# Selective state-space scan followed by a routed ternary feed-forward layer

A Trainium2 kernel in raw Bass, and a series of changes to it. Each change is traced through the code, then its result is given.

The kernel normalises the tokens, projects them, and runs a selective scan as 64 turns, one per batch, channel half and state. The vector queue scans, the pool queue multiplies by C rows, the PE queue sums the products into `yacc` in PSUM, and the sync queue streams B and C rows through small rings. During the turns, expert masks pass through four `mask_sb` slots and are transposed into `wT`. After routing, tokens are scattered into `xs` by expert, reloaded into `xs_sb`, transposed in quads, multiplied with their tile's expert weights, scaled, and scattered to the output. Explicit semaphores order everything between queues: each ring slot has a count for being filled and a count for being released.

## The inputs

The reference program's inputs, by name, type and shape:

~~~text
L0_attn_x: float32 [2, 1024, 256]
L0_attn_W_xproj: float32 [96, 256]
L0_attn_W_dt: float32 [256, 64]
L0_attn_b_dt: float32 [256]
L0_attn_A_log: float32 [256, 16]
L0_attn_D: float32 [256]
L0_ffn_weight: float32 [256, 256]
L0_ffn_scale: float32 [256]
L0_ffn_expert_masks: float32 [32, 256, 256]
L0_ffn_router_w: float32 [32, 256]
~~~

## The kernel

This version passes the check below. Parts that the changes do not touch are left out, as marked.

~~~python
import concourse.bass as bass
from concourse import mybir
from contextlib import ExitStack
P = 128
B, L, D = 2, 1024, 256
R, N = 64, 16
E = 32
T = B * L
TB = T // P
LB = L // P
DH = D // P
HC = 512
LH = L // HC
M = 64
TILES = 64
SLOTS = TILES * M
BLOCKS = SLOTS // P
QUADS = TILES // 4
LOADS = QUADS // 2
ROW = 2 * D + 2
RING = 4
POOL_STATES = (2, 5, 8, 11, 14)
GROUPS = B * DH
TURNS = GROUPS * N
MASK_FROM = N + 4
SPAN = 2 * D + 2 - D
SKIP = 2 * T
EPS = 1e-5
C_ID, C_TRI, C_ONE, C_RE, C_TILE, C_GO, C_TOK, C_END = 0, 128, 256, 384, 416, 480, 992, 1008
def selective_scan_then_routed_ternary_ffn(nc, x, w_xproj, w_dt, b_dt, a_log, d_skip,
# ... lines 31 to 33 left out
    ALU, ACT, AX = mybir.AluOpType, mybir.ActivationFunctionType, mybir.AxisListType
    xs = nc.dram_tensor("sorted_tokens", (SLOTS, ROW), fp32, kind="Internal").ap()
    bc_rows = nc.dram_tensor("bc_rows", (B, 2 * N, L), fp32, kind="Internal").ap()
    ctx = ExitStack()
    with ctx:
        def sb(name, shape, dt=fp32):
            return ctx.enter_context(nc.sbuf_tensor(name, shape, dt))
        def sem(name):
            return ctx.enter_context(nc.semaphore(name))
# ... lines 43 to 80 left out
        rt = sb("rt", [P, TB])
        rstd = sb("rstd", [P, TB])
        shift = sb("shift", [P, TB])
        dA = sb("dA", [P, RING, L])
        xs_sb = sb("xs_sb", [P, 4, 4, ROW])
        h_and_prod = xs_sb[:, :, :, :].rearrange("p s t c -> p (s t c)")
        h = h_and_prod[:, 0:RING * L].rearrange("p (a l) -> p a l", a=RING)
        prod = h_and_prod[:, RING * L:2 * RING * L].rearrange("p (a l) -> p a l", a=RING)
        cb = sb("cb", [P, RING, L])
        route = cb[:, 2:4, :]
        mask_sb = sb("mask_sb", [P, 4, DH, D])
        mask_upper = mask_sb[:, :, :, :].bitcast(bf16).rearrange("p j h (i w) -> p j h i w", w=2)[:, :, :, :, 1]
        wT = sb("wT", [P, E, DH, D], fp16)
        flat = "p a l -> p (a l)"
        before = prod[:, :, :].rearrange(flat)
        wx_nat = before[0:96, 1024:1024 + D]
        wd_nat = before[:, 1536:1536 + DH * R].rearrange("p (h r) -> p h r", h=DH)
        early = wT[:, :, :, :].rearrange("p e h o -> p (e h o)").bitcast(fp32)
        zb = early[:, 0:4 * HC].rearrange("p (q c) -> p q c", q=4)
        soft = early[:, 4 * HC:8 * HC].rearrange("p (q c) -> p q c", q=4)
        bc_rest = early[:, 8 * HC:10 * HC].rearrange("p (c n) -> p c n", c=LH)
# ... lines 102 to 127 left out
        bank = ctx.enter_context(nc.psum_tensor("bank", [P, 8, HC], fp32))
# ... lines 129 to 207 left out
        s_ex = sem("exp_ready")
        s_oh = sem("onehot_ready")
        s_inblk = sem("ranks_in_expert_ready")
        s_rank = sem("ranks_ready")
        s_pos = sem("positions_ready")
        s_te = sem("tile_experts_ready")
        s_scat = sem("scattered")
        s_xs = [sem(f"sorted_loaded{j}") for j in range(4)]
        s_xs0 = sem("first_quad_loaded")
        s_tps = sem("quad_transposed")
        s_tsb = sem("quad_evacuated")
        s_mm = sem("quad_multiplied")
        s_none = sem("no_token_found")
        s_to = sem("to_token_ready")
        s_ysb = sem("tiles_scaled")
# ... lines 223 to 227 left out
        out_v = out.rearrange("b l d -> (b l) d")
        EARLY, LATE = 3, 4
        lanes = slice(R, 96)
        PROMPT = 2
        LAG = 3
        POOLED = TB - 4
        Q4 = TB // 4
        x1_bank = (2, 3, 4, 5, 5, 2, 3, 0)
        logit_bank = (6, 7)
        upto_bank, rank_bank, te_bank = 6, 4, 5
        sign_ps = bank[:, 1, :]
        diff, cand = ([bank[:, logit_bank[half], n * LB * E:(n + 1) * LB * E].rearrange("p (t e) -> p t e", e=E)
                       for half in range(B)] for n in range(2))
        where = bank[:, rank_bank, :].rearrange("p (t e) -> p t e", e=E)
        cnt, ntile = (bank[:, logit_bank[1], LB * E + n * E:LB * E + (n + 1) * E].bitcast(i32) for n in range(2))
        pos_f = bank[:, logit_bank[1], LB * E + 2 * E:LB * E + 2 * E + TB]
        pool_turns = [k for k in range(TURNS) if k % N in POOL_STATES]
        of_pool = [sum(1 for p in pool_turns if p < k) for k in range(TURNS + 1)]
        of_dve = [k - of_pool[k] for k in range(TURNS + 1)]
        masks_done = MASK_FROM + E
        def b_buffer(k):
            half = of_pool[k] % 2
            if k < masks_done:
                return yT[:, 1, half, :]
            return mask_sb[:, 2 * half:2 * half + 2, :, :].rearrange("p j h i -> p (j h i)")
        ROUTER_AT, CENTRE_AT, SIGNS_AT = MASK_FROM, MASK_FROM + 2, MASK_FROM + 4
        LOGITS_AT = {2 * N + 8 + t: t for t in range(LB)}
        HALF_LOGITS_AT = {3 * N + 8 + t: t for t in range(LB)}
        SOFT_AT = {1: 2, 4: 3, 11: 4, 13: 5, 15: 6, 17: 7}
        DELTA_AT = {2: 2, 5: 3, 12: 4, 14: 5, 16: 6, 18: 7}
        COPY_AT = {k + 1: m for k, m in DELTA_AT.items()}
        PROJECT_AT = {7: 0, 9: 1}
        HIGH_AT = {8: 0, 10: 1}
        MIDDLE_AT = {11: 0, 13: 1}
# ... lines 262 to 264 left out
        def _(sp):
            for q in range(4):
                sp.dma_start(x_sb[:, 4 * q:4 * q + 4, :], x_v[:, q // 2, 4 * (q % 2):4 * (q % 2) + 4, :]).then_inc(s_x[q], 16)
            sp.dma_start(w_nat[:, :, :], weight.rearrange("(h p) i -> p h i", p=P)).then_inc(s_late, 16)
            sp.dma_start(rw_nat[:, :], router_w).then_inc(s_late, 16)
            sp.dma_start(dsk[:, :], d_skip.rearrange("(h p) -> p h", p=P),
                         allow_slow_non_contiguous=True).then_inc(s_late, 16)
            sp.dma_start(scale_bc[:, :], scale.partition_broadcast(P)).then_inc(s_late, 16)
            def write_bc(b):
                sp.wait_ge(s_low, LH * (b + 1))
                sp.dma_start(bc_rows[b, :, :], xd[lanes, :]).then_inc(s_dump, 16)
            def load_c(k):
                b, n = k // (DH * N), k % N
                if k >= RING:
                    sp.wait_ge(s_prod, k - RING + 1)
                if k % (DH * N) == 0:
                    sp.wait_ge(s_dump, 16 * (b + 1))
                sp.dma_start(cb[:, k % RING, :], bc_rows[b, N + n, :].partition_broadcast(P)).then_inc(s_c[k % RING], 16)
            def load_b(i):
                k = pool_turns[i]
                b, n = k // (DH * N), k % N
                if i >= 2:
                    sp.wait_ge(s_scan, pool_turns[i - 2] + 1)
                if k >= masks_done:
                    sp.wait_ge(s_mps, E - 2 + 2 * (i % 2))
                sp.dma_start(b_buffer(k), bc_rows[b, n, :].partition_broadcast(P)).then_inc(s_bload[i % 2], 16)
            def write_zeros(blk):
                sp.dma_start(xs[blk * P:(blk + 1) * P, :], zero).then_inc(s_zeroed, 16)
            write_bc(0)
            load_c(0)
            load_c(1)
            if pool_turns:
                sp.wait_ge(s_xnps, 2 * DH * LH)
                load_b(0)
            load_c(2)
            load_c(3)
            if pool_turns:
                load_b(1)
            sp.wait_ge(s_zero, 1)
            for k in range(TURNS):
                for i in range(2, len(pool_turns)):
                    if k == max(pool_turns[i - 2], masks_done - 2 + 2 * (i % 2) if pool_turns[i] >= masks_done else 0):
                        load_b(i)
                if k + RING < TURNS - 1:
                    load_c(k + RING)
                if k < N:
                    write_zeros(2 * k)
                    write_zeros(2 * k + 1)
                if k == N - 4:
                    write_bc(1)
            xs_v = xs.rearrange("(g t p) c -> g p t c", t=4, p=P)
            sp.wait_ge(s_scat, 16 * TB)
            for g in range(LOADS):
                if g >= 4:
                    sp.wait_ge(s_tps, 2 * g - 6)
                    sp.wait_ge(s_fin, 4 * g - 12)
                if g == 0:
                    sp.dma_start(xs_sb[:, 0, 0:2, :], xs_v[0, :, 0:2, :]).then_inc(s_xs0, 16)
                    sp.dma_start(xs_sb[:, 0, 2:4, :], xs_v[0, :, 2:4, :]).then_inc(s_xs[0], 16)
                else:
                    sp.dma_start(xs_sb[:, g % 4, :, :], xs_v[g]).then_inc(s_xs[g % 4], 16)
        @block.gpsimd
        def _(pool):
            pool.memset(zero, 0.0).then_inc(s_zero, 1)
            pool.wait_ge(s_late, 16 * LATE)
            pool.wait_ge(s_cst, 16)
            pool.tensor_scalar(w_neg[:, :, :], w_nat[:, :, :], -0.25, None, ALU.is_lt).then_inc(s_sign, 1)
            pool.tensor_scalar(w_pos[:, :, :], w_nat[:, :, :], 0.25, None, ALU.is_gt).then_inc(s_sign, 1)
            pool.wait_ge(s_sign, 2)
            pool.tensor_tensor(w_nat[:, :, :], w_pos[:, :, :], w_neg[:, :, :], ALU.subtract).then_inc(s_wq, 1)
            for dh in range(DH):
                pool.tensor_scalar(diag_d[:, dh, :], ident, dsk[:, dh:dh + 1], None, ALU.mult).then_inc(s_diag, 1)
            pool.wait_ge(s_rstd, 2)
            for t in range(POOLED, TB):
                pool.tensor_scalar(xn[:, t, :], x_sb[:, t, :], mv[:, t, 0:1], rstd[:, t:t + 1],
                                   ALU.subtract, ALU.mult).then_inc(s_xnpool, 1)
            def bx(k):
                i, b, dh = of_pool[k], k // (DH * N), k // N % DH
                pool.wait_ge(s_bload[i % 2], 16 * (i // 2 + 1))
                pool.wait_ge(s_u, 2 if k < N else 4 if k < 2 * N else 8)
                pool.tensor_tensor(b_buffer(k), b_buffer(k), u[:, dh, b * L:(b + 1) * L], ALU.mult).then_inc(s_gbx, 1)
            def product(k):
                j = k % RING
                pool.wait_ge(s_c[j], 16 * (k // RING + 1))
                pool.wait_ge(s_scan, k + 1)
                if k >= RING:
                    pool.wait_ge(s_sum, k - 3)
                pool.tensor_tensor(prod[:, j, :], h[:, j, :], cb[:, j, :], ALU.mult).then_inc(s_prod, 1)
            def bc_subtract_high(c):
                pool.wait_ge(s_bchi, c + 1)
                pool.tensor_tensor(bc_rest[lanes, c, :], xd[lanes, c * HC:(c + 1) * HC], bc3[lanes, L + c * HC:L + (c + 1) * HC],
                                   ALU.subtract).then_inc(s_rest, 1)
                pool.wait_ge(s_rest, c + 1)
            def bc_subtract_middle(c):
                pool.wait_ge(s_bcmid, c + 1)
                pool.tensor_tensor(bc_low[lanes, c, :], bc_rest[lanes, c, :], bc_mid[lanes, c, :], ALU.subtract).then_inc(s_bclow, 1)
                pool.wait_ge(s_bclow, c + 1)
            for k in range(TURNS):
                if k + 2 in pool_turns:
                    bx(k + 2)
                if k < TURNS - 1:
                    product(k)
                if k in HIGH_AT or k in MIDDLE_AT:
                    pool.wait_ge(s_prod, k + 1)
                if k in HIGH_AT:
                    bc_subtract_high(HIGH_AT[k])
                if k in MIDDLE_AT:
                    bc_subtract_middle(MIDDLE_AT[k])
            pool.wait_ge(s_wt, E)
            pool.wait_ge(s_w2, 4)
            mine = wT[:, E - 8:E, :, :].rearrange("p e h o -> p e (h o)")
            pool.tensor_tensor(mine, mine, wqT[:, :, :].rearrange("p h o -> p (h o)").unsqueeze(1).to_broadcast([P, 8, DH * D]),
                               ALU.mult).then_inc(s_wmp, 1)
            for q in range(Q4 // 2):
                pool.wait_ge(s_hi, q + 1)
                pool.tensor_tensor(high_low[:, 4 * q:4 * q + 4, D:2 * D], xn[:, 4 * q:4 * q + 4, :],
                                   high_low[:, 4 * q:4 * q + 4, 0:D], ALU.subtract).then_inc(s_lo, 1)
            pool.wait_ge(s_lo, Q4 // 2)
            pool.wait_ge(s_zeroed, 16 * BLOCKS)
            for t in range(TB):
                if t == 0 or t == PROMPT:
                    pool.wait_ge(s_pos, 1 if t == 0 else 2)
                if t % LB == 0:
                    pool.wait_ge(s_topw, t // LB + 1)
                if t >= LB and t % 4 == 0:
                    pool.wait_ge(s_lov, t // 4 - Q4 // 2 + 1)
                pool.indirect_dma_start(xs, bass.IndirectOffsetOnAxis(ap=pos[:, t:t + 1], axis=0),
                                        rows[:, t, :], None).then_inc(s_scat, 16)
            pool.memset(xsT_tiles[:, :, :, 1, :].rearrange("p j a t -> p (j a) t"), 0.0).then_inc(s_pad, 1)
            for q in range(QUADS):
                f = q % 4
                for blk in range(2):
                    pool.wait_ge(s_fin, q * 2 + (blk + 1))
                    pool.indirect_dma_start(out_v, bass.IndirectOffsetOnAxis(ap=to_token[:, 2 * f + blk:2 * f + blk + 1], axis=0),
                                            y_sb[:, f, blk, :], None, bounds_check=T - 1, oob_is_err=False).then_inc(s_out[f], 16)
            for f in range(4):
                pool.wait_ge(s_out[f], 32 * (QUADS // 4))
        @block.scalar
        def _(act):
# ... lines 404 to 406 left out
            act.dma_start(bdt[:, :], b_dt.rearrange("(h p) -> p h", p=P),
                          allow_slow_non_contiguous=True).then_inc(s_early, 16)
            act.dma_start(alog[:, :, :], a_log.rearrange("(h p) n -> p h n", p=P)).then_inc(s_alog, 16)
            act.preload_act_table_set("natural_log_exp_and_others")
            def rstd_guess(n, blocks):
                act.wait_ge(s_ve, n)
                act.activation(lnv[:, blocks], ve[:, blocks], ACT.Ln).then_inc(s_lnv, 1)
                act.wait_ge(s_lnv, n)
                act.activation(r0[:, blocks], lnv[:, blocks], ACT.Exp, scale=-0.5).then_inc(s_r0, 1)
            def xnT_out(b, q, src):
                act.wait_ge(s_xnps, DH * LH * b + q + 1)
                dh, c = q % DH, q // DH
                act.activation(xnT[:, dh, b * L + c * HC:b * L + (c + 1) * HC], src, ACT.Copy).then_inc(s_xnsb, 1)
            def low_out(b, c, src):
                act.wait_ge(s_xd, LH * b + c + 1)
                if b:
                    act.wait_ge(s_z, DH * LH)
                    act.wait_ge(s_bc3, LH)
                    act.wait_ge(s_dump, 16)
                act.activation(xd[:, c * HC:(c + 1) * HC], src[0:96, :], ACT.Copy).then_inc(s_low, 1)
# ... lines 427 to 440 left out
            def delta_out(m):
                dh, c = m // 2 % DH, m % 2
                cols = slice(m // 4 * L + c * HC, m // 4 * L + (c + 1) * HC)
                act.wait_ge(s_u, m + 1)
                act.activation(delta[:, dh, cols], delta_ps, ACT.Copy).then_inc(s_dsb, 1)
            def bc_move(c, part):
                src = (bc_mid, bc_low)[part]
                act.activation(bc3[32 * part:32 * part + 32, L + c * HC:L + (c + 1) * HC], src[lanes, c, :],
                               ACT.Copy).then_inc(s_bc3, 1)
# ... lines 450 to 465 left out
            def load_mask(e):
                act.dma_start(mask_sb[:, e % 4, :, :], masks[e:e + 1, :, :].rearrange("e (h p) i -> p (e h) i", p=P)
                              ).then_inc(s_mask[e % 4], 16)
            def mask_out(e):
                act.wait_ge(s_mps, e + 1)
                if e + 4 < E:
                    load_mask(e + 4)
                if e == E - 4:
                    act.wait_ge(s_zeroed, 16 * BLOCKS)
                act.activation(wT[:, e, :, :].rearrange("p h o -> p (h o)"), mask_ps, ACT.Copy).then_inc(s_wt, 1)
# ... lines 476 to 486 left out
            def y_out(g, c=None):
                act.wait_ge(s_sum, N * (g + 1) if c is None else TURNS + c)
                cols = slice(0, L) if c is None else slice(c * HC, (c + 1) * HC)
                act.activation(yT[:, g // DH, g % DH, cols], yacc[:, cols], ACT.Copy).then_inc(s_yT, 1)
# ... lines 491 to 533 left out
            def x1_out(r):
                act.wait_ge(s_yps, r + 1)
                act.activation(x1[:, 2 * r:2 * r + 2, :], bank[:, x1_bank[r], :].rearrange("p (t d) -> p t d", d=D),
                               ACT.Copy).then_inc(s_x1, 1)
            def apply(t):
                act.activation(xn[:, t, :], x1[:, t, :], ACT.Identity, scale=rstd[:, t:t + 1],
                               bias=shift[:, t:t + 1]).then_inc(s_xn2, 1)
            def high_part(q):
                act.activation(high_low[:, 4 * q:4 * q + 4, 0:D], xn[:, 4 * q:4 * q + 4, :], ACT.Copy).then_inc(s_hi, 1)
            def exp_of(half):
                t = slice(half * LB, (half + 1) * LB)
                act.wait_ge(s_diffs, half + 1)
                act.activation(ex[:, t, :], ex[:, t, :], ACT.Exp).then_inc(s_ex, 1)
# ... lines 547 to 580 left out
            high_part(3)
            def quad_out(q, j, head=False):
                act.wait_ge(s_tps, q + 1)
                if not head:
                    act.wait_ge(s_mm, q - 1)
                act.activation(xsT_tiles[:, j, :, 0::2, :], bank[:, j, :].bitcast(fp16).rearrange("p (a s t) -> p a s t", s=2, t=M),
                               ACT.Copy).then_inc(s_tsb, 1)
            act.wait_ge(s_pad, 1)
            quad_out(0, 0, head=True)
            quad_out(1, 1, head=True)
            with act.Fori(1, QUADS // 2) as i:
                for j in range(2):
                    quad_out(i * 2 + j, j)
        @block.vector
        def _(dve):
            step = [0]
            def then_next(ins):
                step[0] += 1
                ins.then_inc(s_dve, 1)
                dve.wait_ge(s_dve, step[0])
            def norm_stats(blocks, src=x_sb, between=None):
                for t in range(blocks.start, blocks.stop):
                    if x_wait and t % 4 == 0:
                        dve.wait_ge(s_x[t // 4], 16)
                    last = dve.bn_stats(st[:, t, :], src[:, t, :])
# ... lines 606 to 610 left out
                then_next(last)
                dve.tensor_scalar(ve[:, blocks], mv[:, blocks, 1], EPS, None, ALU.add).then_inc(s_ve, 1)
                if between is not None:
                    between(1)
            def norm_apply(n, blocks, done, src=x_sb, apply=None):
                dve.wait_ge(s_r0, n)
                then_next(dve.tensor_tensor(rr[:, blocks], r0[:, blocks], r0[:, blocks], ALU.mult))
                then_next(dve.tensor_tensor(rt[:, blocks], rr[:, blocks], ve[:, blocks], ALU.mult))
                then_next(dve.tensor_scalar(rr[:, blocks], rt[:, blocks], -0.5, 1.5, ALU.mult, ALU.add))
                dve.tensor_tensor(rstd[:, blocks], rr[:, blocks], r0[:, blocks], ALU.mult).then_inc(s_rstd, 1)
                dve.wait_ge(s_rstd, n)
                for t in range(blocks.start, blocks.stop if apply is None else apply):
                    dve.tensor_scalar(xn[:, t, :], src[:, t, :], mv[:, t, 0:1], rstd[:, t:t + 1],
                                      ALU.subtract, ALU.mult).then_inc(done, 1)
# ... lines 625 to 642 left out
            def bc_high(c):
                dve.wait_ge(s_low, LH + c + 1)
                dve.tensor_copy(bc3[lanes, L + c * HC:L + (c + 1) * HC], xd[lanes, c * HC:(c + 1) * HC]).then_inc(s_bchi, 1)
            def bc_middle(c):
                dve.wait_ge(s_rest, c + 1)
                dve.tensor_copy(bc_mid[lanes, c, :], bc_rest[lanes, c, :]).then_inc(s_bcmid, 1)
            def delta_u(m):
                b, dh, c = m // 4, m // 2 % DH, m % 2
                cols = slice(b * L + c * HC, b * L + (c + 1) * HC)
                dve.wait_ge(s_soft, m + 1)
                to = delta[:, dh, cols] if m < 2 else delta_ps
                dve.scalar_tensor_tensor(to, zb[:, m % 4, :], 0.0, soft[:, m % 4, :] if m < 2 else to, ALU.max, ALU.add).then_inc(s_delta, 1)
                dve.wait_ge(s_delta, m + 1)
                dve.tensor_tensor(u[:, dh, cols], to, xnT[:, dh, cols], ALU.mult).then_inc(s_u, 1)
            x_wait = True
            norm_stats(slice(0, LB))
            norm_apply(1, slice(0, LB), s_xn)
            dve.wait_ge(s_cst, 16)
            then_next(dve.tensor_tensor(pick[:, :], ident[0:96, 0:32], ident[0:96, 32:64], ALU.add))
            dve.tensor_tensor(pick[:, :], pick[:, :], ident[0:96, 64:96], ALU.add).then_inc(s_pick, 1)
            dve.tensor_copy(ident_bf[:, :], ident).then_inc(s_idbf, 1)
            norm_stats(slice(LB, TB))
            norm_apply(2, slice(LB, TB), s_xn, apply=POOLED)
            dve.wait_ge(s_amul, 1)
            dve.tensor_scalar(a_neg[:, :, :], a_exp[:, :, :], -1.0, None, ALU.mult).then_inc(s_a, 1)
            bc_parts()
            for m in range(2):
                delta_u(m)
            def scan(k):
                b, dh, j = k // (DH * N), k // N % DH, k % RING
                if k in pool_turns:
                    decays, bx = b_ps[k % 2], b_buffer(k)
                    dve.wait_ge(s_gbx, of_pool[k] + 1)
                else:
                    decays, bx = dA[:, j, :], b_ps[k % 2]
                    dve.wait_ge(s_bready, of_dve[k] + 1)
                    dve.tensor_tensor(bx, bx, u[:, dh, b * L:(b + 1) * L], ALU.mult).then_inc(s_bx, 1)
                    dve.wait_ge(s_bx, of_dve[k] + 1)
                dve.wait_ge(s_da, k + 1)
                if k >= RING:
                    dve.wait_ge(s_prod, k - 3)
                dve.tensor_tensor_scan(h[:, j, :], decays, bx, 0.0, ALU.mult, ALU.add).then_inc(s_scan, 1)
            dve.wait_ge(s_u, 2)
            for k in range(TURNS):
                if k % N == 0 and k:
                    dve.wait_ge(s_u, 4 if k == N else 8)
                scan(k)
                if k in DELTA_AT:
# ... lines 691 to 693 left out
                if k in MIDDLE_AT:
                    bc_middle(MIDDLE_AT[k])
            x_wait = False
            last = TURNS - 1
            dve.wait_ge(s_crow, 1)
            dve.wait_ge(s_scan, TURNS)
            dve.wait_ge(s_sum, last - 3)
            for c in range(LH):
                cols = slice(c * HC, (c + 1) * HC)
                dve.tensor_tensor(prod[:, last % RING, cols], h[:, last % RING, cols], b_ps[(last + 1) % 2][:, cols],
                                  ALU.mult).then_inc(s_last, 1)
            def stats(half, first):
                for t in range(half * LB + first * 4, half * LB + first * 4 + 4):
                    if t % 2 == 0:
                        dve.wait_ge(s_x1, t // 2 + 1)
                    last = dve.bn_stats(st[:, t, :], x1[:, t, :])
                if first == 0:
                    return
                then_next(last)
                for t in range(half * LB, half * LB + LB):
                    last = dve.bn_aggr(mv[:, t, :], st[:, t, :])
                then_next(last)
                blocks = slice(half * LB, half * LB + LB)
                dve.tensor_scalar(ve[:, blocks], mv[:, blocks, 1], EPS, None, ALU.add).then_inc(s_ve, 1)
            def rstd_and_shift(half):
                blocks = slice(half * LB, half * LB + LB)
                dve.wait_ge(s_r0, half + 3)
                then_next(dve.tensor_tensor(rr[:, blocks], r0[:, blocks], r0[:, blocks], ALU.mult))
                then_next(dve.tensor_tensor(rt[:, blocks], rr[:, blocks], ve[:, blocks], ALU.mult))
                then_next(dve.tensor_scalar(rr[:, blocks], rt[:, blocks], -0.5, 1.5, ALU.mult, ALU.add))
                dve.tensor_tensor(rstd[:, blocks], rr[:, blocks], r0[:, blocks], ALU.mult).then_inc(s_rstd, 1)
                dve.wait_ge(s_rstd, half + 3)
                dve.scalar_tensor_tensor(shift[:, blocks], mv[:, blocks, 0], -1.0, rstd[:, blocks],
                                         ALU.mult, ALU.mult).then_inc(s_shift, 1)
            from_end = cst[:, C_RE:C_RE + E].unsqueeze(1).to_broadcast([P, LB, E])
            def largest(half):
                t = slice(half * LB, (half + 1) * LB)
                dve.wait_ge(s_logit, half + 1)
                then_next(dve.tensor_reduce(mx[:, t], diff[half], AX.X, ALU.max))
                dve.tensor_tensor(diff[half], diff[half], mx[:, t].unsqueeze(2).to_broadcast([P, LB, E]), ALU.subtract).then_inc(s_diff, 1)
            def one_hot(half):
                t = slice(half * LB, (half + 1) * LB)
                dve.wait_ge(s_diff, half + 1)
                then_next(dve.scalar_tensor_tensor(cand[half], diff[half], 0.0, from_end, ALU.is_equal, ALU.mult))
                then_next(dve.tensor_reduce(first[:, t], cand[half], AX.X, ALU.max))
                dve.tensor_tensor(oh[:, t, :], cand[half], first[:, t].unsqueeze(2).to_broadcast([P, LB, E]), ALU.is_equal).then_inc(s_oh, 1)
            def scaled(half):
                t = slice(half * LB, (half + 1) * LB)
                dve.tensor_tensor(ex[:, t, :], diff[half], rstd[:, t].unsqueeze(2).to_broadcast([P, LB, E]),
                                  ALU.mult).then_inc(s_diffs, 1)
            def weights(half):
                t = slice(half * LB, (half + 1) * LB)
                dve.wait_ge(s_ex, half + 1)
                then_next(dve.tensor_reduce(se[:, t], ex[:, t, :], AX.X, ALU.add))
                dve.reciprocal(top_w[:, t], se[:, t])
                dve.tensor_copy(token[:, t], cst[:, C_TOK + half * LB:C_TOK + (half + 1) * LB]).then_inc(s_topw, 1)
# ... lines 750 to 784 left out
            then_next(dve.tensor_scalar(past, incl[0:TILES, :], cst[0:TILES, C_TOK:C_TOK + 1], None, ALU.is_lt))
            dve.tensor_reduce(te_f, past, AX.X, ALU.add).then_inc(s_tcol, 1)
            dve.wait_ge(s_trow, 1)
            dve.tensor_scalar(te[:, :], bank[0:1, te_bank, 0:TILES], float(E - 1), None, ALU.min).then_inc(s_te, 1)
            dve.wait_ge(s_wt, E)
            dve.wait_ge(s_w2, 4)
            dve.wait_ge(s_wps, 5)
            for e in range(0, E - 8, 8):
                eight = wT[:, e:e + 8, :, :].rearrange("p e h o -> p e (h o)")
                dve.tensor_tensor(eight, eight, sign_ps.unsqueeze(1).to_broadcast([P, 8, DH * D]), ALU.mult).then_inc(s_wm, 1)
            def finish(q, s, times, sent=None):
                f, rows_of = s % 4, xs_sb[:, s // 2, 2 * (s % 2):2 * (s % 2) + 2, :]
                here = slice(2 * f, 2 * f + 2)
                dve.wait_ge(s_xs0 if s == 0 and sent is None else s_xs[s // 2], times)
                if sent is not None:
                    dve.wait_ge(s_out[f], sent)
                dve.tensor_scalar(no_token[:, here], rows_of[:, :, SPAN - 1], 0.0, float(SKIP), ALU.is_equal, ALU.mult).then_inc(s_none, 1)
                dve.wait_ge(s_mm, q + 1)
                dve.tensor_tensor(y_sb[:, f, :, :], bank[:, 2 + f, :].rearrange("p (t d) -> p t d", t=2),
                                  scale_bc[:, :].unsqueeze(1).to_broadcast([P, 2, D]), ALU.mult).then_inc(s_ysb, 1)
                dve.wait_ge(s_none, q + 1)
                dve.scalar_tensor_tensor(to_token[:, here], no_token[:, here], -1.0, rows_of[:, :, SPAN - 1],
                                         ALU.add, ALU.add).then_inc(s_to, 1)
                dve.wait_ge(s_ysb, q + 1)
                dve.wait_ge(s_to, q + 1)
                for blk in range(2):
                    dve.scalar_tensor_tensor(y_sb[:, f, blk, :], y_sb[:, f, blk, :], rows_of[:, blk, SPAN - 2:SPAN - 1],
                                             rows_of[:, blk, SPAN:SPAN + D], ALU.mult, ALU.add).then_inc(s_fin, 1)
            for s in range(8):
                finish(s, s, 16, sent=32 if s >= 4 else None)
# ... lines 815 to 818 left out
        def _(pe):
# ... lines 820 to 837 left out
            def project(b, c, dst):
                cols = slice(b * L + c * HC, b * L + (c + 1) * HC)
                pe.wait_ge(s_xnsb, DH * LH * b + DH * (c + 1))
                for dh in range(DH):
                    mm = pe.matmul(dst[0:96, :], wxT[:, dh, :], xnT[:, dh, cols], start=(dh == 0), stop=(dh == DH - 1))
                mm.then_inc(s_xd, 1)
            def delta_in(m, dst):
                b, dh, c = m // 4, m // 2 % DH, m % 2
                pe.wait_ge(s_low, LH * b + c + 1)
                pe.matmul(dst, wdT[:, dh * P:(dh + 1) * P], xd[0:R, c * HC:(c + 1) * HC], start=True, stop=True).then_inc(s_z, 1)
# ... lines 848 to 869 left out
            def b_rows(k):
                b, n = k // (DH * N), k % N
                if k >= 2:
                    pe.wait_ge(s_scan, k - 1)
                for c in range(LH):
                    cols = slice(b * L + c * HC, b * L + (c + 1) * HC)
                    mm = pe.matmul(b_ps[k % 2][:, c * HC:(c + 1) * HC], pick[:, n:n + 1].to_broadcast([96, P]),
                                   bc3[:, cols], start=True, stop=True)
                mm.then_inc(s_bready, 1)
            def turn_signs(dst):
                for ic in range(DH):
                    for oc in range(DH):
                        mm = pe.transpose(dst[:, ic * D + oc * P:ic * D + (oc + 1) * P],
                                          w_nat[:, oc, ic * P:(ic + 1) * P], ident)
                mm.then_inc(s_wps, 1)
            def turn_mask(e, j, times):
                pe.wait_ge(s_mask[j], times)
                pe.wait_ge(s_wt, e)
                for ic in range(DH):
                    for oc in range(DH):
                        mm = pe.transpose(mask_ps[:, ic * D + oc * P:ic * D + (oc + 1) * P],
                                          mask_upper[:, j, oc, ic * P:(ic + 1) * P], ident_bf[:, :])
                mm.then_inc(s_mps, 1)
            def skip_and_residual(g, t):
                b, dh = g // DH, g % DH
                cols = yacc[:, t * P:(t + 1) * P]
                pe.matmul(cols, diag_d[:, dh, :], xnT[:, dh, b * L + t * P:b * L + (t + 1) * P],
                          start=False, stop=False, skip_group_check=True)
                pe.matmul(cols, x_sb[:, b * LB + t, dh * P:(dh + 1) * P], ident,
                          start=False, stop=False, skip_group_check=True)
            def sums(k, j, first=False, last=False, apart=False):
                if k < TURNS - 1:
                    pe.wait_ge(s_prod, k + 1)
                for c in range(LH):
                    if k == TURNS - 1:
                        pe.wait_ge(s_last, c + 1)
                    mm = pe.matmul(yacc[:, c * HC:(c + 1) * HC], ident, prod[:, j, c * HC:(c + 1) * HC],
                                   start=first, stop=last, skip_group_check=True)
                    if apart and c == 0:
                        mm.then_inc(s_sum, 1)
                mm.then_inc(s_sum, 1)
            for q in range(DH):
                turn_xn(1, q, bank[:, xn_bank[q], :])
# ... lines 913 to 918 left out
            pe.wait_ge(s_xnsb, DH * LH + 3)
            def logits(half, t, dh, first):
                return pe.matmul(bank[:, logit_bank[half], t * E:(t + 1) * E], yT[:, half, dh, t * P:(t + 1) * P],
                                 rw_mid[:, dh, :], start=first, stop=(dh == DH - 1), skip_group_check=True)
            def last_c_row():
                k = TURNS - 1
                pe.wait_ge(s_scan, k)
                for c in range(LH):
                    cols = slice(L + c * HC, L + (c + 1) * HC)
                    mm = pe.matmul(b_ps[(k + 1) % 2][:, c * HC:(c + 1) * HC], pick[:, N + k % N:N + k % N + 1].to_broadcast([96, P]),
                                   bc3[:, cols], start=True, stop=True)
                mm.then_inc(s_crow, 1)
            for k in range(TURNS):
# ... lines 932 to 935 left out
                    pe.wait_ge(s_bc3, LH + 4)
                if k + 1 < TURNS and k + 1 not in pool_turns:
                    b_rows(k + 1)
                if k >= N and n == LAG:
                    pe.wait_ge(s_yT, g)
                if k >= LAG:
                    sums(k - LAG, (k - LAG) % RING, first=(n == LAG), last=(n == LAG - 1))
                if RING <= n < RING + LB:
                    skip_and_residual(g, n - RING)
                if k == 1:
                    pe.wait_ge(s_xnsb, 2 * DH * LH)
                prepare(k)
                if k == ROUTER_AT:
# ... lines 949 to 953 left out
                if k == CENTRE_AT:
                    pe.wait_ge(s_w2, 2)
                    for dh in range(DH):
                        here = rw_mid_ps[:, E * dh:E * dh + E]
# ... lines 958 to 961 left out
                if k == SIGNS_AT:
                    pe.wait_ge(s_w2, 3)
                    pe.wait_ge(s_wq, 1)
                    turn_signs(r_ps)
                if k in LOGITS_AT:
                    pe.wait_ge(s_w2, 4)
                    for dh in range(DH):
                        mm = logits(0, LOGITS_AT[k], dh, first=(dh == 0))
                    if LOGITS_AT[k] == LB - 1:
                        mm.then_inc(s_logit, 1)
                if k in HALF_LOGITS_AT:
                    pe.wait_ge(s_wt, E)
                    pe.wait_ge(s_yT, GROUPS - 1)
                    logits(1, HALF_LOGITS_AT[k], 0, first=(HALF_LOGITS_AT[k] == 0))
                if 0 <= k - MASK_FROM < E:
                    turn_mask(k - MASK_FROM, k % 4, 16 * ((k - MASK_FROM) // 4 + 1))
            def turn_x1(r):
                for t in range(2):
                    for dh in range(DH):
                        blk = 2 * r + t
                        mm = pe.transpose(bank[:, x1_bank[r], t * D + dh * P:t * D + (dh + 1) * P],
                                          yT[:, blk // LB, dh, (blk % LB) * P:(blk % LB + 1) * P], ident)
                mm.then_inc(s_yps, 1)
            sums(TURNS - 3, (TURNS - 3) % RING)
            pe.wait_ge(s_scan, TURNS)
            turn_x1(0)
            turn_x1(1)
            pe.wait_ge(s_last, LH)
            turn_x1(2)
            turn_x1(3)
            sums(TURNS - 2, (TURNS - 2) % RING)
            sums(TURNS - 1, (TURNS - 1) % RING, last=True, apart=True)
            for c in range(LH):
                pe.wait_ge(s_yT, GROUPS + c)
                for t in range(4 * c, 4 * c + 4):
                    mm = logits(1, t, 1, first=False)
            mm.then_inc(s_logit, 1)
            pe.wait_ge(s_x1, 4)
            for r in range(4, 8):
                turn_x1(r)
            def keep_clock(n, dst):
                for _ in range(n):
                    pe.matmul(dst, ident16[:, :], wqT[:, :, :].rearrange("p h o -> p (h o)"), start=True, stop=True)
# ... lines 1005 to 1007 left out
            pe.matmul(bank[:, upto_bank, :].rearrange("p (e t) -> p e t", e=E), ones_bf[:, :], oh[:, :, :].rearrange("p t e -> p e t"),
                      start=True, stop=True)
            pe.matmul(bank[:, rank_bank, :], tri_bf[:, :], oh_f, start=True, stop=True).then_inc(s_rank, 1)
            turn_signs(sign_ps)
            pe.wait_ge(s_x1, 8)
            pe.wait_ge(s_tcol, 1)
            pe.matmul(bank[0:1, te_bank, 0:TILES], te_f, ident[0:TILES, 0:TILES], start=True, stop=True).then_inc(s_trow, 1)
            pe.wait_ge(s_te, 1)
            pe.wait_ge(s_scat, 16 * TB)
            keep_clock(8, bank[:, 5, :])
            pe.wait_ge(s_wm, E // 8 - 1)
            pe.wait_ge(s_wmp, 1)
            def turn(q, s, times, head=False):
                j = s % 2
                pe.wait_ge(s_xs0 if s == 0 and head else s_xs[s // 2], times)
                if not head:
                    pe.wait_ge(s_tsb, q - 1)
                tps = bank[:, j, :].bitcast(fp16)
                parts = xs_sb[:, s // 2, 2 * (s % 2):2 * (s % 2) + 2, 0:D].bitcast(fp16)
                for blk in range(2):
                    for part in range(4):
                        at = (4 * blk + part) * P
                        mm = pe.transpose(tps[:, at:at + P], parts[:, blk, part * P:(part + 1) * P], ident16[:, :])
                mm.then_inc(s_tps, 1)
            def experts_of(q):
                _, experts = nc.values_load_multi_w_load_instructions(
                    te[0:1, bass.ds(q * 4, 4)], engines=[mybir.EngineType.PE], min_val=0, max_val=E - 1,
                    skip_runtime_bounds_check_because="VectorE takes the minimum with E - 1, and a count is not negative")
                return experts
            def multiply(q, f, experts, head=False):
                pe.wait_ge(s_tsb, q + 1)
                if not head:
                    pe.wait_ge(s_ysb, q - 3)
                for tile in range(4):
                    blk, odd = tile // 2, tile % 2
                    for part in range(4):
                        mm = pe.matmul(bank[:, 2 + f, blk * D:(blk + 1) * D],
                                       xsT[:, f % 2, blk, part, odd * M:odd * M + P],
                                       wT[:, bass.ds(experts[tile], 1), part % 2, :].rearrange("p e o -> p (e o)"),
                                       start=(odd == 0 and part == 0), stop=(odd == 1 and part == 3))
                mm.then_inc(s_mm, 1)
            experts = [experts_of(q) for q in range(2)]
            for s in range(8):
                turn(s, s, 16, head=(s < 2))
                if s:
                    multiply(s - 1, (s - 1) % 4, experts[(s - 1) % 2], head=(s < 5))
                    experts[(s - 1) % 2] = experts_of(s + 1)
            with pe.Fori(1, QUADS // 8) as i:
                for s in range(8):
                    turn(i * 8 + s, s, i * 16 + 16)
                    multiply(i * 8 + (s - 1), (s - 1) % 4, experts_of(i * 8 + (s - 1)))
            multiply(QUADS - 1, 3, experts_of(QUADS - 1))
_INS = ['L0_attn_x', 'L0_attn_W_xproj', 'L0_attn_W_dt', 'L0_attn_b_dt', 'L0_attn_A_log', 'L0_attn_D',
# ... lines 1061 to 1072 left out
def kernel(**inputs):
# ... lines 1074 to 1079 left out
    for name in _INS + ["constants"]:
        a = _constants() if name == "constants" else _np.ascontiguousarray(inputs[name])
        arrays[f"in_{name}_dram"] = a
        args.append(nc.dram_tensor(f"in_{name}_dram", a.shape, _mybir.dt.from_np(a.dtype), kind="ExternalInput").ap())
    args.append(nc.dram_tensor("out_0_dram", (B, L, D), _mybir.dt.float32, kind="ExternalOutput").ap())
# ... lines 1085 to 1088 left out
~~~

## The check

Each version is built for the chip and then run in the instruction-level simulator with its race detector on. The run must end, and the outputs must be finite and agree with the reference within bounds. A version can fail by a data race (a PSUM bank conflict among them), a semaphore race, a deadlock, NaN or inf, wrong values, a read of memory that it has not written, or a refusal by the build. The simulator fills memory that was never written with NaN and refuses most reads of bytes that still belong to an earlier tile.

## Change 1, to the kernel above

~~~diff
--- before.py
+++ after.py
@@ -288,6 +288,11 @@
                 if k >= masks_done:
                     sp.wait_ge(s_mps, E - 2 + 2 * (i % 2))
                 sp.dma_start(b_buffer(k), bc_rows[b, n, :].partition_broadcast(P)).then_inc(s_bload[i % 2], 16)
+            def load_mask(e):
+                if e >= 4:
+                    sp.wait_ge(s_mps, e - 3)
+                sp.dma_start(mask_sb[:, e % 4, :, :], masks[e:e + 1, :, :].rearrange("e (h p) i -> p (e h) i", p=P)
+                             ).then_inc(s_mask[e % 4], 16)
             def write_zeros(blk):
                 sp.dma_start(xs[blk * P:(blk + 1) * P, :], zero).then_inc(s_zeroed, 16)
             write_bc(0)
@@ -305,13 +310,19 @@
                 for i in range(2, len(pool_turns)):
                     if k == max(pool_turns[i - 2], masks_done - 2 + 2 * (i % 2) if pool_turns[i] >= masks_done else 0):
                         load_b(i)
-                if k + RING < TURNS - 1:
+                if k + RING < TURNS:
                     load_c(k + RING)
                 if k < N:
                     write_zeros(2 * k)
                     write_zeros(2 * k + 1)
                 if k == N - 4:
                     write_bc(1)
+                e = k - MASK_FROM + 8
+                if 0 <= e < 4:
+                    load_mask(e)
+                e = k - MASK_FROM + 3
+                if 4 <= e < E:
+                    load_mask(e)
             xs_v = xs.rearrange("(g t p) c -> g p t c", t=4, p=P)
             sp.wait_ge(s_scat, 16 * TB)
             for g in range(LOADS):
@@ -362,19 +373,13 @@
             for k in range(TURNS):
                 if k + 2 in pool_turns:
                     bx(k + 2)
-                if k < TURNS - 1:
-                    product(k)
+                product(k)
                 if k in HIGH_AT or k in MIDDLE_AT:
                     pool.wait_ge(s_prod, k + 1)
                 if k in HIGH_AT:
                     bc_subtract_high(HIGH_AT[k])
                 if k in MIDDLE_AT:
                     bc_subtract_middle(MIDDLE_AT[k])
-            pool.wait_ge(s_wt, E)
-            pool.wait_ge(s_w2, 4)
-            mine = wT[:, E - 8:E, :, :].rearrange("p e h o -> p e (h o)")
-            pool.tensor_tensor(mine, mine, wqT[:, :, :].rearrange("p h o -> p (h o)").unsqueeze(1).to_broadcast([P, 8, DH * D]),
-                               ALU.mult).then_inc(s_wmp, 1)
             for q in range(Q4 // 2):
                 pool.wait_ge(s_hi, q + 1)
                 pool.tensor_tensor(high_low[:, 4 * q:4 * q + 4, D:2 * D], xn[:, 4 * q:4 * q + 4, :],
~~~

The change adds a `load_mask` to the sync queue, extends `load_c` and the pool's `product` to the last turn, and removes the pool's multiply of the last eight experts in `wT`. Two things are to be checked: whether each `mask_sb` slot is filled exactly once per mask, as `turn_mask` counts on `s_mask`, and whether `s_wmp` reaches the 1 that the PE queue awaits.

`turn_mask` awaits `16 * ((k - MASK_FROM) // 4 + 1)` on its slot's semaphore, so mask 0 counts on 16 in `s_mask[0]` and mask 4 on 32. That is one load of 16 per mask. The activation queue already delivers these: its own `load_mask` writes the same `mask_sb[:, e % 4, :, :]`, and `mask_out(e)` issues `load_mask(e + 4)`. The diff keeps all of it.

The sync queue now loads every mask again. `load_mask(0)` is issued at k = 12, where `if e >= 4:` skips the only wait. Ahead of it the queue has waited on counts such as `s_low`, `s_dump` and `s_prod`, never on `s_mask[0]`, which the PE queue first awaits at turn 20. Two DMAs from different queues therefore write slot 0 unordered. The Trainium skill's page "DMA: Bandwidth & Descriptors" gives only the completion semaphore as an order.

The deleted multiply also carried `.then_inc(s_wmp, 1)`, while `pe.wait_ge(s_wmp, 1)` stays at a count of 0. That wait comes after the scan and the scatter, so the double write of `mask_sb` is met first.

Verdict: it fails with a data race.

Result: the version failed with a data race.

~~~text
RaceCondition: Single-core race (core 0)
WRITE(mask_sb) without proper synchronization with prior op WRITE(mask_sb) that updates mask_loaded0 to 16, but this WRITE only waited on mask_loaded0 >= 0. Both are SDMA packets (numbered per (queue, engine) ring, over the whole run, in the order their producers registered them): prior is packets on HWDGE queue of Activation (qActDynamicHW) engines 0,1,2,3,4,5,6,7,8,9,10,11,12,13,14,15 (#5 on engine 0); current is packets on HWDGE queue of SP (qSPDynamicHW) engines 0,1,2,3,4,5,6,7,8,9,10,11,12,13,14,15 (#59 on engine 0): different DMA queues, and nothing but a waited semaphore orders packets  [cut]
[cut]
~~~

## Change 2, to the kernel above

~~~diff
--- before.py
+++ after.py
@@ -795,7 +795,7 @@
             def finish(q, s, times, sent=None):
                 f, rows_of = s % 4, xs_sb[:, s // 2, 2 * (s % 2):2 * (s % 2) + 2, :]
                 here = slice(2 * f, 2 * f + 2)
-                dve.wait_ge(s_xs0 if s == 0 and sent is None else s_xs[s // 2], times)
+                dve.wait_ge(s_xs[s // 2], times)
                 if sent is not None:
                     dve.wait_ge(s_out[f], sent)
                 dve.tensor_scalar(no_token[:, here], rows_of[:, :, SPAN - 1], 0.0, float(SKIP), ALU.is_equal, ALU.mult).then_inc(s_none, 1)
~~~

The change makes `finish` wait on `s_xs[s // 2]` in every case, so its first call no longer waits on `s_xs0`. Two things are to be checked: whether the first read of `rows_of` into `no_token` is ordered after the load of `xs_sb[:, 0, 0:2, :]`, and whether `s_xs[0]` reaches 16 without depending on anything that follows that first `finish`.

For g = 0 the sync queue issues two DMAs back to back: `xs_sb[:, 0, 0:2, :]` raising `s_xs0`, then `xs_sb[:, 0, 2:4, :]` raising `s_xs[0]`. The first `finish` reads the former and now awaits the latter's 16. Both sides of both copies have 128 as slowest dimension, so each runs on all 16 engines of the one sync row. The Trainium skill's page "DMA: Bandwidth & Descriptors" states that an engine's increment is a strongly ordered write, landing only after every earlier write from that engine. Sixteen counts in `s_xs[0]` therefore mean that all 16 engines have also landed their share of the first copy. The read into `no_token` is ordered.

Before g = 0 stands `sp.wait_ge(s_scat, 16 * TB)`, and no wait lies between the two DMAs. The second copy thus needs nothing beyond what the first needs. Its scatters precede the pool's first wait on `s_fin`. The slot's next load, g = 4, awaits `s_fin` of 4, which `finish` for s = 0 and 1 supplies, so no circle forms.

Verdict: it passes the check.

Result: the version passed the check.

## Change 3, to the kernel above

~~~diff
--- before.py
+++ after.py
@@ -303,7 +303,7 @@
             sp.wait_ge(s_zero, 1)
             for k in range(TURNS):
                 for i in range(2, len(pool_turns)):
-                    if k == max(pool_turns[i - 2], masks_done - 2 + 2 * (i % 2) if pool_turns[i] >= masks_done else 0):
+                    if k == pool_turns[i - 2]:
                         load_b(i)
                 if k + RING < TURNS - 1:
                     load_c(k + RING)
~~~

The change issues each later `load_b(i)` on the sync queue at turn `pool_turns[i - 2]`, where the first two loads into `mask_sb` used to be held to a later turn. Two things are to be checked: whether `s_mps` can reach the count awaited in `load_b` without any `load_c` queued behind it, and whether the waits inside `load_b` alone keep each `b_buffer` half from being overwritten early.

Only two loads move. `pool_turns` from 52 on are 53, 56, 59 and 62, with i = 16 to 19. `load_b(16)` goes from turn 50 to `pool_turns[14]` = 46, and `load_b(17)` from 52 to 50; the others keep 53 and 56.

`load_b(16)` awaits `s_mps` of 30, given by `turn_mask(29, ...)` at PE turn 49. That turn's `sums` takes the product of turn 46, while `load_c` has been issued through turn 49. `load_b(17)` awaits 32, from PE turn 51, whose `sums` takes turn 48 and whose `s_yT` wait needs sums through turn 47; `load_c` is then out through 53. The counts come without any load queued behind.

Half 0 is `mask_sb` slots 0 and 1, last used by masks 28 and 29. Half 1 is slots 2 and 3, last used by 30 and 31. `E - 2 + 2 * (i % 2)` is 30 or 32, exactly past those transposes, and no mask is loaded after 31. For i = 18 and 19, `s_scan` of 54 and 57 puts the refill after the scans of turns 53 and 56.

Verdict: it passes the check.

Result: the version passed the check.

## Change 4, on top of change 3

~~~diff
--- before.py
+++ after.py
@@ -19,6 +19,7 @@
 LOADS = QUADS // 2
 ROW = 2 * D + 2
 RING = 4
+HELD = 6
 POOL_STATES = (2, 5, 8, 11, 14)
 GROUPS = B * DH
 TURNS = GROUPS * N
@@ -84,15 +85,15 @@
         dA = sb("dA", [P, RING, L])
         xs_sb = sb("xs_sb", [P, 4, 4, ROW])
         h_and_prod = xs_sb[:, :, :, :].rearrange("p s t c -> p (s t c)")
-        h = h_and_prod[:, 0:RING * L].rearrange("p (a l) -> p a l", a=RING)
-        prod = h_and_prod[:, RING * L:2 * RING * L].rearrange("p (a l) -> p a l", a=RING)
+        h = h_and_prod[:, 0:HELD * L].rearrange("p (a l) -> p a l", a=HELD)
+        b_apart = h_and_prod[:, HELD * L:(HELD + 2) * L].rearrange("p (a l) -> p a l", a=2)
         cb = sb("cb", [P, RING, L])
         route = cb[:, 2:4, :]
         mask_sb = sb("mask_sb", [P, 4, DH, D])
         mask_upper = mask_sb[:, :, :, :].bitcast(bf16).rearrange("p j h (i w) -> p j h i w", w=2)[:, :, :, :, 1]
         wT = sb("wT", [P, E, DH, D], fp16)
         flat = "p a l -> p (a l)"
-        before = prod[:, :, :].rearrange(flat)
+        before = h_and_prod[:, 4 * L:8 * L]
         wx_nat = before[0:96, 1024:1024 + D]
         wd_nat = before[:, 1536:1536 + DH * R].rearrange("p (h r) -> p h r", h=DH)
         early = wT[:, :, :, :].rearrange("p e h o -> p (e h o)").bitcast(fp32)
@@ -244,12 +245,8 @@
         pool_turns = [k for k in range(TURNS) if k % N in POOL_STATES]
         of_pool = [sum(1 for p in pool_turns if p < k) for k in range(TURNS + 1)]
         of_dve = [k - of_pool[k] for k in range(TURNS + 1)]
-        masks_done = MASK_FROM + E
         def b_buffer(k):
-            half = of_pool[k] % 2
-            if k < masks_done:
-                return yT[:, 1, half, :]
-            return mask_sb[:, 2 * half:2 * half + 2, :, :].rearrange("p j h i -> p (j h i)")
+            return b_apart[:, of_pool[k] % 2, :]
         ROUTER_AT, CENTRE_AT, SIGNS_AT = MASK_FROM, MASK_FROM + 2, MASK_FROM + 4
         LOGITS_AT = {2 * N + 8 + t: t for t in range(LB)}
         HALF_LOGITS_AT = {3 * N + 8 + t: t for t in range(LB)}
@@ -285,21 +282,16 @@
                 b, n = k // (DH * N), k % N
                 if i >= 2:
                     sp.wait_ge(s_scan, pool_turns[i - 2] + 1)
-                if k >= masks_done:
-                    sp.wait_ge(s_mps, E - 2 + 2 * (i % 2))
                 sp.dma_start(b_buffer(k), bc_rows[b, n, :].partition_broadcast(P)).then_inc(s_bload[i % 2], 16)
             def write_zeros(blk):
                 sp.dma_start(xs[blk * P:(blk + 1) * P, :], zero).then_inc(s_zeroed, 16)
             write_bc(0)
             load_c(0)
             load_c(1)
-            if pool_turns:
-                sp.wait_ge(s_xnps, 2 * DH * LH)
-                load_b(0)
+            load_b(0)
             load_c(2)
             load_c(3)
-            if pool_turns:
-                load_b(1)
+            load_b(1)
             sp.wait_ge(s_zero, 1)
             for k in range(TURNS):
                 for i in range(2, len(pool_turns)):
@@ -347,9 +339,8 @@
                 j = k % RING
                 pool.wait_ge(s_c[j], 16 * (k // RING + 1))
                 pool.wait_ge(s_scan, k + 1)
-                if k >= RING:
-                    pool.wait_ge(s_sum, k - 3)
-                pool.tensor_tensor(prod[:, j, :], h[:, j, :], cb[:, j, :], ALU.mult).then_inc(s_prod, 1)
+                here = h[:, k % HELD, :]
+                pool.tensor_tensor(here, here, cb[:, j, :], ALU.mult).then_inc(s_prod, 1)
             def bc_subtract_high(c):
                 pool.wait_ge(s_bchi, c + 1)
                 pool.tensor_tensor(bc_rest[lanes, c, :], xd[lanes, c * HC:(c + 1) * HC], bc3[lanes, L + c * HC:L + (c + 1) * HC],
@@ -679,9 +670,9 @@
                     dve.tensor_tensor(bx, bx, u[:, dh, b * L:(b + 1) * L], ALU.mult).then_inc(s_bx, 1)
                     dve.wait_ge(s_bx, of_dve[k] + 1)
                 dve.wait_ge(s_da, k + 1)
-                if k >= RING:
-                    dve.wait_ge(s_prod, k - 3)
-                dve.tensor_tensor_scan(h[:, j, :], decays, bx, 0.0, ALU.mult, ALU.add).then_inc(s_scan, 1)
+                if k >= HELD:
+                    dve.wait_ge(s_sum, k - HELD + 1)
+                dve.tensor_tensor_scan(h[:, k % HELD, :], decays, bx, 0.0, ALU.mult, ALU.add).then_inc(s_scan, 1)
             dve.wait_ge(s_u, 2)
             for k in range(TURNS):
                 if k % N == 0 and k:
@@ -697,10 +688,9 @@
             last = TURNS - 1
             dve.wait_ge(s_crow, 1)
             dve.wait_ge(s_scan, TURNS)
-            dve.wait_ge(s_sum, last - 3)
             for c in range(LH):
                 cols = slice(c * HC, (c + 1) * HC)
-                dve.tensor_tensor(prod[:, last % RING, cols], h[:, last % RING, cols], b_ps[(last + 1) % 2][:, cols],
+                dve.tensor_tensor(h[:, last % HELD, cols], h[:, last % HELD, cols], b_ps[(last + 1) % 2][:, cols],
                                   ALU.mult).then_inc(s_last, 1)
             def stats(half, first):
                 for t in range(half * LB + first * 4, half * LB + first * 4 + 4):
@@ -903,7 +893,7 @@
                 for c in range(LH):
                     if k == TURNS - 1:
                         pe.wait_ge(s_last, c + 1)
-                    mm = pe.matmul(yacc[:, c * HC:(c + 1) * HC], ident, prod[:, j, c * HC:(c + 1) * HC],
+                    mm = pe.matmul(yacc[:, c * HC:(c + 1) * HC], ident, h[:, j, c * HC:(c + 1) * HC],
                                    start=first, stop=last, skip_group_check=True)
                     if apart and c == 0:
                         mm.then_inc(s_sum, 1)
@@ -939,7 +929,7 @@
                 if k >= N and n == LAG:
                     pe.wait_ge(s_yT, g)
                 if k >= LAG:
-                    sums(k - LAG, (k - LAG) % RING, first=(n == LAG), last=(n == LAG - 1))
+                    sums(k - LAG, (k - LAG) % HELD, first=(n == LAG), last=(n == LAG - 1))
                 if RING <= n < RING + LB:
                     skip_and_residual(g, n - RING)
                 if k == 1:
~~~

The change makes `h` a ring of `HELD` slots that `product` overwrites in place, drops `prod`, and moves the pool's B rows to `b_apart`, dropping the `s_mps` and `s_xnps` waits. Two things are to be checked: whether the closing `sums` calls, indexed modulo `RING`, name the `h` slots of their turns, and whether `load_b` fills `b_apart` only once `before`, sharing those bytes, is no longer needed.

`product(k)` overwrites `h[:, k % HELD, :]`, and the vector queue's last multiply fills `h[:, last % HELD, cols]`. The closing calls name 61 % 4 = 1, 62 % 4 = 2 and 63 % 4 = 3. Modulo 6 these turns also give 1, 2 and 3, since 60 divides by both, so the slots are right. Reuse is ordered too: `scan(k)` awaits `s_sum` of k - 5, which is the sum of turn k - 6, the slot's last reader.

`before` covers floats 4096 to 8191 of `h_and_prod`, and `b_apart` 6144 to 8191. `wx_nat` lies at 5120 to 5375 and `wd_nat` at 5632 to 5759, both in `h` slot 5 and below `b_apart`. Slot 5 is first written by `scan(5)`, which awaits `s_gbx` of 2. `bx(5)` stands behind `product(1)` on the pool queue, the first writer of those bytes in the version it starts from.

`load_b(0)` follows the waits for `s_low` of 2 and `s_dump` of 16. Later fills await the `s_scan` count of the half's previous reader.

Verdict: it passes the check.

Result: the version passed the check.

## Change 5, on top of change 4

~~~diff
--- before.py
+++ after.py
@@ -245,8 +245,12 @@
         pool_turns = [k for k in range(TURNS) if k % N in POOL_STATES]
         of_pool = [sum(1 for p in pool_turns if p < k) for k in range(TURNS + 1)]
         of_dve = [k - of_pool[k] for k in range(TURNS + 1)]
+        masks_done = MASK_FROM + E
         def b_buffer(k):
-            return b_apart[:, of_pool[k] % 2, :]
+            half = of_pool[k] % 2
+            if k < masks_done:
+                return yT[:, 1, half, :]
+            return mask_sb[:, 2 * half:2 * half + 2, :, :].rearrange("p j h i -> p (j h i)")
         ROUTER_AT, CENTRE_AT, SIGNS_AT = MASK_FROM, MASK_FROM + 2, MASK_FROM + 4
         LOGITS_AT = {2 * N + 8 + t: t for t in range(LB)}
         HALF_LOGITS_AT = {3 * N + 8 + t: t for t in range(LB)}
@@ -972,15 +976,15 @@
                         mm = pe.transpose(bank[:, x1_bank[r], t * D + dh * P:t * D + (dh + 1) * P],
                                           yT[:, blk // LB, dh, (blk % LB) * P:(blk % LB + 1) * P], ident)
                 mm.then_inc(s_yps, 1)
-            sums(TURNS - 3, (TURNS - 3) % RING)
+            sums(TURNS - 3, (TURNS - 3) % HELD)
             pe.wait_ge(s_scan, TURNS)
             turn_x1(0)
             turn_x1(1)
             pe.wait_ge(s_last, LH)
             turn_x1(2)
             turn_x1(3)
-            sums(TURNS - 2, (TURNS - 2) % RING)
-            sums(TURNS - 1, (TURNS - 1) % RING, last=True, apart=True)
+            sums(TURNS - 2, (TURNS - 2) % HELD)
+            sums(TURNS - 1, (TURNS - 1) % HELD, last=True, apart=True)
             for c in range(LH):
                 pe.wait_ge(s_yT, GROUPS + c)
                 for t in range(4 * c, 4 * c + 4):
~~~

The change points `b_buffer` back at `yT` and, from `masks_done` on, at `mask_sb`, and indexes the closing `sums` calls modulo `HELD`. Two things are to be checked: whether the first `load_b` calls are ordered after every earlier use of `yT[:, 1]`, and whether each `load_b` into `mask_sb` is ordered after `turn_mask` has read the last masks in that half.

`load_b(0)` serves turn 2, so it now fills `yT[:, 1, 0, :]`. In the kernel above, the line directly before a first load into this buffer is `sp.wait_ge(s_xnps, 2 * DH * LH)`, a count of 8. `xnT_out` shows that `s_xnps` counts the transposes of `xn`, four per batch, so that wait holds the load until batch 1 of `xn` has been read, which points to shared bytes. The version it starts from has no such wait, and the diff adds none.

Here the sync queue reaches `load_b(0)` on `s_low` of 2 and `s_dump` of 16. `low_out` for batch 0 follows `project(0, c)`, which awaits `s_xnsb` of 2 and 4, and `xnT_out(0, 3, ...)` awaits `s_xnps` of 4. Counts 5 to 8 belong to batch 1, and nothing orders those PE reads before the DMA's write. This is a race on `xn`.

The `mask_sb` half is open as well. `load_b(16)` writes slots 0 and 1 at turn 46 behind `s_scan` of 47 alone, while `turn_mask` reads masks 28 and 29 there at PE turns 48 and 49. `load_b(0)` stands before the turn loop, so its race is met first.

Verdict: it fails with a data race.

Result: the version failed with a data race.

~~~text
RaceCondition: Single-core race (core 0)
WRITE(xn) without proper synchronization with prior op READ(xn) which is PE instruction #27, but this WRITE is only synchronized with PE instructions through #24. The current op is SDMA packets on HWDGE queue of SP (qSPDynamicHW) engines 0,1,2,3,4,5,6,7,8,9,10,11,12,13,14,15 (#11 on engine 0).
Prior Instruction I-2088 :  PE Matmult wait:S[xn_ready]>=9 out=[dt.float32@bank_set+1024:[[4096, 128], [1, 128]]] in=[dt.float32@cst_set:[[1008, 128], [1, 128]], dt.float32@xn_set+2048:[[4096, 128], [1, 128]]] start_tensor_calc=True stop_tensor_calc=True is_transpose=True tile_size=(128, 128) tile_position=(0, 0) 
[cut]
~~~
